# Projection scratch moved to a right-side pool, early load of the feed-forward weights, and retimed attention and normalisation steps in the sandwich layer kernel

A Trainium2 kernel in Tile, reviewed for correctness before it was run.

## The reference

~~~python
import numpy as np
import jax
import jax.numpy as jnp
def _softmax(x, axis=-1):
    return jax.nn.softmax(x, axis=axis)
def _gelu(x):
    return jax.nn.gelu(x, approximate=True)
def _silu(x):
    return jax.nn.silu(x)
def _sigmoid(x):
    return jax.nn.sigmoid(x)
def _layernorm(x, axis=-1, eps=1e-05):
    m = jnp.mean(x, axis=axis, keepdims=True)
    v = jnp.var(x, axis=axis, keepdims=True)
    return (x - m) / jnp.sqrt(v + eps)
def _scatter_add(tgt, idx, src, axis=0):
    return tgt.at[idx].add(src)
def _segment_sum(src, seg, n):
    return jax.ops.segment_sum(src, seg, n)
kernel_name = 'mk_sandwich_d1_jaxref_r4_75e187'
def setup_inputs(seed: int=0):
    np.random.seed(seed)
    _w = jnp.asarray
    def _L0_attn_setup():
        import jax, jax.numpy as jnp
        import numpy as np
        EMBED = 1024
        HEADS = 16
        HEAD_DIM = EMBED // HEADS
        ROT = 64
        B, S = (1, 512)
        MASK_VAL = -1000000000.0
        def _rotate_every_two(x):
            r = jnp.stack((x[..., 1::2], x[..., ::2]), axis=-1)
            return r.reshape(x.shape)
        def _fixed_pos_embedding(seq_len, rot_dim):
            inv_freq = 1.0 / 10000.0 ** (jnp.arange(0, rot_dim, 2, dtype=jnp.float32) / rot_dim)
            t = jnp.arange(seq_len, dtype=jnp.float32)
            sinusoid = jnp.einsum('i,j->ij', t, inv_freq)
            return (jnp.sin(sinusoid), jnp.cos(sinusoid))
        def _apply_rotary(x, sin, cos):
            sin = jnp.repeat(sin[None, :, None, :], 2, axis=3)
            cos = jnp.repeat(cos[None, :, None, :], 2, axis=3)
            return x * cos + _rotate_every_two(x) * sin
        key = jax.random.key(seed)
        ks = jax.random.split(key, 5)
        sc = 0.02
        return {'hidden_states': jax.random.normal(ks[0], (B, S, EMBED), jnp.float32), 'Wq': jax.random.normal(ks[1], (EMBED, EMBED), jnp.float32) * sc, 'Wk': jax.random.normal(ks[2], (EMBED, EMBED), jnp.float32) * sc, 'Wv': jax.random.normal(ks[3], (EMBED, EMBED), jnp.float32) * sc, 'Wo': jax.random.normal(ks[4], (EMBED, EMBED), jnp.float32) * sc}
    _L0_attn_in = _L0_attn_setup()
    def _L0_ffn_setup():
        import jax, jax.numpy as jnp
        import numpy as np
        LORA_RANK = 16
        LORA_ALPHA = 16
        LORA_SCALE = LORA_ALPHA / LORA_RANK
        key = jax.random.key(seed)
        k1, k2, k3, k4, k5 = jax.random.split(key, 5)
        B, S, D_IN, D_OUT, N_LORA, R = (8, 512, 1024, 1024, 3, LORA_RANK)
        std = 1.0 / np.sqrt(D_IN)
        x = jax.random.normal(k1, (B, S, D_IN), dtype=jnp.float32)
        weight = jax.random.truncated_normal(k2, -3.0, 3.0, (D_OUT, D_IN), dtype=jnp.float32) * std
        bias = jax.random.normal(k3, (D_OUT,), dtype=jnp.float32) * 0.01
        lora_A = jax.random.normal(k4, (N_LORA, R, D_IN), dtype=jnp.float32) * std
        lora_B = jax.random.normal(k5, (N_LORA, D_OUT, R), dtype=jnp.float32) * 0.02
        lora_start_indices = jnp.arange(4, dtype=jnp.int64) * 2
        return {'x': x, 'weight': weight, 'bias': bias, 'lora_A': lora_A, 'lora_B': lora_B, 'lora_start_indices': lora_start_indices}
    _L0_ffn_in = _L0_ffn_setup()
    _d = {'L0_attn_hidden_states': _L0_attn_in['hidden_states'], 'L0_attn_Wq': _L0_attn_in['Wq'], 'L0_attn_Wk': _L0_attn_in['Wk'], 'L0_attn_Wv': _L0_attn_in['Wv'], 'L0_attn_Wo': _L0_attn_in['Wo'], 'L0_ffn_weight': _L0_ffn_in['weight'], 'L0_ffn_bias': _L0_ffn_in['bias'], 'L0_ffn_lora_A': _L0_ffn_in['lora_A'], 'L0_ffn_lora_B': _L0_ffn_in['lora_B'], 'L0_ffn_lora_start_indices': _L0_ffn_in['lora_start_indices']}
    _x0 = _d['L0_attn_hidden_states']
    _d['L0_attn_hidden_states'] = jax.random.normal(jax.random.fold_in(jax.random.key(seed), 1), (8, 512, 1024), dtype=_x0.dtype)
    del _x0
    return _d
def reference(L0_attn_hidden_states, L0_attn_Wq, L0_attn_Wk, L0_attn_Wv, L0_attn_Wo, L0_ffn_weight, L0_ffn_bias, L0_ffn_lora_A, L0_ffn_lora_B, L0_ffn_lora_start_indices):
    def _L0_attn_ref(hidden_states, Wq, Wk, Wv, Wo):
        import jax, jax.numpy as jnp
        import numpy as np
        EMBED = 1024
        HEADS = 16
        HEAD_DIM = EMBED // HEADS
        ROT = 64
        B, S = (1, 512)
        MASK_VAL = -1000000000.0
        def _rotate_every_two(x):
            r = jnp.stack((x[..., 1::2], x[..., ::2]), axis=-1)
            return r.reshape(x.shape)
        def _fixed_pos_embedding(seq_len, rot_dim):
            inv_freq = 1.0 / 10000.0 ** (jnp.arange(0, rot_dim, 2, dtype=jnp.float32) / rot_dim)
            t = jnp.arange(seq_len, dtype=jnp.float32)
            sinusoid = jnp.einsum('i,j->ij', t, inv_freq)
            return (jnp.sin(sinusoid), jnp.cos(sinusoid))
        def _apply_rotary(x, sin, cos):
            sin = jnp.repeat(sin[None, :, None, :], 2, axis=3)
            cos = jnp.repeat(cos[None, :, None, :], 2, axis=3)
            return x * cos + _rotate_every_two(x) * sin
        b, s, e = hidden_states.shape
        q = (hidden_states @ Wq).reshape(b, s, HEADS, HEAD_DIM)
        k = (hidden_states @ Wk).reshape(b, s, HEADS, HEAD_DIM)
        v = (hidden_states @ Wv).reshape(b, s, HEADS, HEAD_DIM)
        sin, cos = _fixed_pos_embedding(s, ROT)
        q = jnp.concatenate([_apply_rotary(q[..., :ROT], sin, cos), q[..., ROT:]], axis=-1)
        k = jnp.concatenate([_apply_rotary(k[..., :ROT], sin, cos), k[..., ROT:]], axis=-1)
        q = q.transpose(0, 2, 1, 3)
        k = k.transpose(0, 2, 1, 3)
        v = v.transpose(0, 2, 1, 3)
        logits = jnp.einsum('bhqd,bhkd->bhqk', q, k)
        causal = jnp.tril(jnp.ones((s, s), dtype=bool))[None, None]
        logits = jnp.where(causal, logits, MASK_VAL)
        logits = logits / jnp.sqrt(jnp.float32(HEAD_DIM))
        attn = jax.nn.softmax(logits, axis=-1)
        out = jnp.einsum('bhqk,bhkd->bhqd', attn, v)
        out = out.transpose(0, 2, 1, 3).reshape(b, s, e)
        return out @ Wo
    def _L0_ffn_ref(x, weight, bias, lora_A, lora_B, lora_start_indices):
        import jax, jax.numpy as jnp
        import numpy as np
        LORA_RANK = 16
        LORA_ALPHA = 16
        LORA_SCALE = LORA_ALPHA / LORA_RANK
        y = jnp.einsum('bsd,od->bso', x, weight) + bias
        B = x.shape[0]
        seg = jnp.searchsorted(lora_start_indices, jnp.arange(B), side='right') - 1
        adapter_idx = jnp.clip(seg - 1, 0, lora_A.shape[0] - 1)
        A = lora_A[adapter_idx]
        Bw = lora_B[adapter_idx]
        lo = jnp.einsum('bsr,bor->bso', jnp.einsum('bsd,brd->bsr', x, A), Bw) * LORA_SCALE
        use_lora = (seg > 0)[:, None, None]
        return y + jnp.where(use_lora, lo, jnp.zeros((), dtype=y.dtype))
    x = L0_attn_hidden_states
    x = x + _layernorm(_L0_attn_ref(_layernorm(x, axis=-1), L0_attn_Wq, L0_attn_Wk, L0_attn_Wv, L0_attn_Wo), axis=-1)
    x = x + _layernorm(_L0_ffn_ref(_layernorm(x, axis=-1), L0_ffn_weight, L0_ffn_bias, L0_ffn_lora_A, L0_ffn_lora_B, L0_ffn_lora_start_indices), axis=-1)
    return x
_drawn_inputs = setup_inputs
def setup_inputs(seed=0):
    import zlib
    import numpy as np
    out = dict(_drawn_inputs(seed))
    spreads = {}
    factors = {'L0_ffn_bias': 8.0}
    for name, (base, spread) in spreads.items():
        noise = np.random.default_rng([zlib.crc32(name.encode()), seed]).standard_normal(out[name].shape)
        drawn = base * np.exp(spread * noise) if base else spread * noise
        out[name] = jnp.asarray(drawn.astype(out[name].dtype))
    for name, factor in factors.items():
        out[name] = (out[name] * factor).astype(out[name].dtype)
    return out
~~~

## The kernel before

This version passed the check below.

~~~python
from collections import defaultdict
from contextlib import ExitStack
import concourse.bass as bass
import concourse.tile as tile
from concourse import mybir
from concourse.bass import ts
from concourse.masks import make_identity
from concourse._compat import with_exitstack
F32 = mybir.dt.float32
I32 = mybir.dt.int32
AF = mybir.ActivationFunctionType
ALU = mybir.AluOpType
PSUM = bass.MemoryType.PSUM
DRAM = bass.MemoryType.DRAM
P = 128
B, S, E = 8, 512, 1024
HEADS, HD = 16, 64
NT = S // P
NK = E // P
NH = NK // 2
HT = S // 2
NQUAD = HEADS // 4
HALF = 512
NLORA, RANK = 3, 16
NR = NLORA * RANK
EPS = 1e-5
MASK_VAL = -1e9
PRODUCTS = [
    ("L11", "R11", "a"),
    ("S2", "T2", "b"),
    ("S1", "T1", "c"),
    ("S3", "T3", "b"),
    ("L12", "R21", "a"),
    ("L22", "T4", "d"),
    ("S4", "R22", "c"),
]
NP = len(PRODUCTS)
class Product:
    def __init__(self, nc, pool, tmp, shape, name, mm, dest, extra=None):
        self.nc, self.pool, self.tmp, self.shape, self.name = nc, pool, tmp, shape, name
        self.mm, self.dest, self.extra = mm, dest, extra or {}
        self.acc, self.t = {}, {}
    def product(self, n):
        left, right, a = PRODUCTS[n]
        first = a not in self.acc
        if first:
            self.acc[a] = self.pool.tile(self.shape, F32, tag="acc", name=f"acc{a}_{self.name}")
        self.mm(self.acc[a], left, right, first, self.extra.get(n))
    def _tmp(self, n):
        self.t[n] = self.tmp.tile(self.shape, F32, tag=n, name=f"{n}_{self.name}")
        return self.t[n]
    def drain(self, n):
        nc, t, acc = self.nc, self.t, self.acc
        add = lambda out, x, a: nc.vector.tensor_tensor(out, acc[a], x, op=ALU.add)
        if n == 1:
            nc.scalar.copy(self._tmp("p1"), acc["a"])
        elif n == 2:
            add(self._tmp("u2"), t["p1"], "b")
        elif n == 4:
            add(self._tmp("u3"), t["p1"], "b")
            add(self.dest(1, 1), t["u3"], "c")
        elif n == 5:
            nc.scalar.copy(self.dest(0, 0), acc["a"])
        elif n == 6:
            add(self.dest(1, 0), t["u3"], "d")
        elif n == 7:
            add(self.dest(0, 1), t["u2"], "c")
@with_exitstack
def sandwich_kernel(
    ctx: ExitStack,
    tc: tile.TileContext,
    x: bass.AP,
    wq: bass.AP,
    wk: bass.AP,
    wv: bass.AP,
    wo: bass.AP,
    wf: bass.AP,
    lora_a: bass.AP,
    lora_b: bass.AP,
    bias: bass.AP,
    starts: bass.AP,
    rope: bass.AP,
    lora_idx: bass.AP,
    out: bass.AP,
):
    nc = tc.nc
    ctx.enter_context(tc.manual_schedule())
    const = ctx.enter_context(tc.tile_pool(name="const", bufs=1))
    dram = ctx.enter_context(tc.tile_pool(name="dram", bufs=1, space=DRAM))
    ident = const.tile([P, P], F32, name="ident")
    make_identity(nc, ident)
    eps = const.tile([P, 1], F32, name="eps")
    nc.gpsimd.memset(eps, EPS)
    eps_sd = const.tile([P, 1], F32, name="eps_sd")
    def moments(pool, src, mv, name):
        st = pool.tile([P, 2, 6], F32, tag="bnst", name=f"bnst_{name}")
        for g in range(2):
            nc.vector.bn_stats(st[:, g, :], src[:, ts(g, HALF)])
        nc.vector.bn_aggr(mv, st)
    def rstd_of(pool, var, n, name):
        sd = pool.tile([P, n], F32, tag="sd", name=f"sd_{name}")
        nc.scalar.activation(sd, var, AF.Sqrt, bias=eps, scale=1.0)
        rs = pool.tile([P, n], F32, tag="rstd", name=f"rstd_{name}")
        nc.vector.reciprocal(rs, sd)
        return rs
    def normed(dst, src, mean, rs):
        nc.vector.tensor_scalar(dst, src, mean, rs, op0=ALU.subtract, op1=ALU.mult)
    def left_sums(L, s1, s2, s4):
        L11, L12, L21, L22 = (L[f"L{n}"] for n in ("11", "12", "21", "22"))
        L.update(S1=s1, S2=s2, S3=L21, S4=s4)
        return [
            lambda eng: eng.tensor_tensor(s1, L21, L22, op=ALU.add),
            lambda eng: eng.tensor_tensor(s2, s1, L11, op=ALU.subtract),
            lambda eng: eng.tensor_tensor(L21, L11, L21, op=ALU.subtract),
            lambda eng: eng.tensor_tensor(s4, L12, s2, op=ALU.subtract),
        ]
    def right_sums(eng, R, t1, t2, t3, t4):
        eng.tensor_tensor(t1, R["R12"], R["R11"], op=ALU.subtract)
        eng.tensor_tensor(t2, R["R22"], t1, op=ALU.subtract)
        eng.tensor_tensor(t3, R["R22"], R["R12"], op=ALU.subtract)
        eng.tensor_tensor(t4, R["R21"], t2, op=ALU.subtract)
        R.update(T1=t1, T2=t2, T3=t3, T4=t4)
    attn = [dram.tile([P, NK, S], F32, name=f"attn_{b}") for b in range(B)]
    phase_a = ExitStack()
    streams = ExitStack()
    qkvp = phase_a.enter_context(tc.tile_pool(name="qkv", bufs=2))
    work = phase_a.enter_context(tc.tile_pool(name="work", bufs=2))
    small = phase_a.enter_context(tc.tile_pool(name="small", bufs=4))
    ac = phase_a.enter_context(tc.tile_pool(name="ac", bufs=1))
    ps_p = phase_a.enter_context(tc.tile_pool(name="ps_p", bufs=3, space=PSUM))
    ps_s = phase_a.enter_context(tc.tile_pool(name="ps_s", bufs=1, space=PSUM))
    ps_t = phase_a.enter_context(tc.tile_pool(name="ps_t", bufs=2, space=PSUM))
    ps_v = phase_a.enter_context(tc.tile_pool(name="ps_v", bufs=1, space=PSUM))
    xp = streams.enter_context(tc.tile_pool(name="xp", bufs=4, side="right"))
    xtp = streams.enter_context(tc.tile_pool(name="xtp", bufs=2, side="right"))
    wp = streams.enter_context(tc.tile_pool(name="wp", bufs=2, side="right"))
    xs, rs_x, mv_x = {}, {}, {}
    def load_x(b, t):
        xs[b, t] = xp.tile([P, E], F32, tag="x", name=f"x_{b}_{t}")
        nc.sync.dma_start(out=xs[b, t], in_=x[b, ts(t, P), :])
    def stats_x(b, t):
        if t % 2 == 0:
            mv_x[b, t // 2] = small.tile([P, 2, 2], F32, tag="mv", name=f"mv_{b}_{t}")
        moments(small, xs[b, t], mv_x[b, t // 2][:, t % 2, :], f"{b}_{t}")
    def rstd_x(b, h):
        rs_x[b, h] = rstd_of(small, mv_x[b, h][:, :, 1], 2, f"x{b}_{h}")
    def norm_x(b, t):
        h, c = divmod(t, 2)
        normed(xs[b, t], xs[b, t], mv_x[b, h][:, c, 0:1], rs_x[b, h][:, c : c + 1])
    xr = {}
    def open_xt(b):
        xr[b] = {
            n: xtp.tile([P, NH, HT], F32, tag=n, name=f"{n}_{b}")
            for n in ("R11", "R12", "R21", "R22", "T1", "T2", "T4")
        }
    def transpose_x(b, t, g):
        pt = ps_t.tile([P, NH, P], F32, tag="tp", name=f"ptx_{b}_{t}_{g}")
        for k in range(NH):
            nc.tensor.transpose(pt[:, k, :], xs[b, t][:, ts(NH * g + k, P)], ident)
        return pt
    def keep_xt(b, t, g, pt):
        j, c = divmod(t, 2)
        nc.scalar.copy(xr[b][f"R{g + 1}{j + 1}"][:, :, ts(c, P)], pt)
    def sums_x(b, eng):
        R = xr[b]
        right_sums(eng, R, R["T1"], R["T2"], R["R12"], R["T4"])
    def prepare_x(b):
        ev = defaultdict(list)
        for t in range(NT):
            ev[t].append(lambda t=t: load_x(b, t))
        ev[8].append(lambda: open_xt(b))
        for t in range(NT):
            ev[6 + 2 * t + (t // 2) * 6].append(lambda t=t: stats_x(b, t))
        for h in range(2):
            ev[10 + 10 * h].append(lambda h=h: rstd_x(b, h))
            for c in range(2):
                ev[12 + 10 * h + c].append(lambda h=h, c=c: norm_x(b, 2 * h + c))
        at = [21, 22, 23, 30, 31, 32, 42, 43]
        for n in range(8):
            t, g = divmod(n, 2)
            ev[at[n]].append(("pe", lambda t=t, g=g: transpose_x(b, t, g)))
            ev[at[n]].append(("post", lambda pt, t=t, g=g: keep_xt(b, t, g, pt)))
        ev[46].append(lambda: sums_x(b, nc.gpsimd))
        return ev
    cos = ac.tile([P, S], F32, name="cos")
    sin = ac.tile([P, S], F32, name="sin")
    mask = ac.tile([P, S], F32, name="mask")
    w_in = {"q": wq, "k": wk, "v": wv}
    ws = {}
    def slab_of(n):
        u, w = divmod(n, 3)
        return u, "qkv"[w]
    N_SLABS = 3 * B * NQUAD
    def load_w(n):
        if n >= N_SLABS:
            return
        u, w = slab_of(n)
        raw = wp.tile([P, 2, 2, NH, P], F32, tag="raw", bufs=3, name=f"w{w}_{u}")
        nc.sync.dma_start(out=raw, in_=w_in[w][u % NQUAD])
        ws[n] = {f"L{i + 1}{j + 1}": raw[:, i, j] for i in range(2) for j in range(2)}
    def sums_w(n, eng):
        if n >= N_SLABS:
            return
        u, w = slab_of(n)
        c = wp.tile([P, 3, NH, P], F32, tag="sums", name=f"s{w}_{u}")
        for op in left_sums(ws[n], c[:, 0], c[:, 1], c[:, 2]):
            op(eng)
    heads = {}
    def open_heads(u):
        heads[u] = {
            "q": qkvp.tile([P, 2, S], F32, tag="q", name=f"q_{u}"),
            "k": qkvp.tile([P, 2, S], F32, tag="k", name=f"k_{u}"),
            "v": qkvp.tile([P, NT, 2 * P], F32, tag="v", name=f"v_{u}"),
        }
    def slab(n):
        u, w = slab_of(n)
        R, L = xr[u // NQUAD], ws[n]
        name = f"{w}{u}"
        if w == "v":
            def mm(acc, left, right, first, _):
                for c in range(2):
                    for k in range(NH):
                        nc.tensor.matmul(
                            acc[:, ts(c, P)],
                            lhsT=R[right][:, k, ts(c, P)],
                            rhs=L[left][:, k, :],
                            start=(first and c == 0 and k == 0),
                            stop=True,
                            skip_group_check=True,
                        )
            def dest(i, j):
                return heads[u]["v"][:, 2 * j : 2 * j + 2, ts(i, P)]
            return Product(nc, ps_p, work, [P, HT], name, mm, dest), None
        eo = [work.tile([P, S], F32, tag="eo"[i] + "w", name=f"{'eo'[i]}{name}") for i in range(2)]
        def mm(acc, left, right, first, _):
            for k in range(NH):
                nc.tensor.matmul(
                    acc,
                    lhsT=L[left][:, k, :],
                    rhs=R[right][:, k, :],
                    start=(first and k == 0),
                    stop=True,
                    skip_group_check=True,
                )
        return Product(nc, ps_p, work, [P, HT], name, mm, lambda i, j: eo[i][:, ts(j, HT)]), eo
    def rotate(n, eo, step, m):
        u, w = slab_of(n)
        e, o = eo
        if step == 0:
            for i in range(4):
                m[i] = work.tile([P, S], F32, tag=f"m{i}", bufs=1, name=f"m{i}{w}_{u}")
            nc.vector.tensor_tensor(m[0], e, cos, op=ALU.mult)
            nc.vector.tensor_tensor(m[1], o, sin, op=ALU.mult)
            nc.gpsimd.tensor_tensor(m[0], m[0], m[1], op=ALU.add)
        elif step == 1:
            nc.vector.tensor_tensor(m[2], o, cos, op=ALU.mult)
            nc.vector.tensor_tensor(m[3], e, sin, op=ALU.mult)
            nc.gpsimd.tensor_tensor(m[2], m[2], m[3], op=ALU.add)
        else:
            for c in range(2):
                for h in range(4):
                    r = (h % 2) * HD + c * 32
                    nc.sync.dma_start(
                        out=heads[u][w][r : r + 32, h // 2, :],
                        in_=m[2 * c][h * 32 : (h + 1) * 32, :],
                    )
    class Pair:
        def __init__(self, u, i):
            self.u, self.i = u, i
            self.name = f"{u}_{i}"
            self.pr, self.sm, self.ps = {}, {}, {}
        def scores(self, qbs):
            qT, kT = heads[self.u]["q"], heads[self.u]["k"]
            ps = ps_s.tile([P, 2, S], F32, tag="s", name=f"s_{self.name}_{qbs[0]}")
            at = 0
            for qb in qbs:
                L = (qb + 1) * P
                for j in range(2):
                    r = slice(j * HD, (j + 1) * HD)
                    nc.tensor.matmul(
                        ps[:, j, at : at + L],
                        lhsT=qT[r, self.i, ts(qb, P)],
                        rhs=kT[r, self.i, :L],
                        start=True,
                        stop=True,
                    )
                self.ps[qb] = ps[:, :, at : at + L]
                at += L
        def exps(self, qbs):
            pr = work.tile([P, 2, S], F32, tag="pr", bufs=4, name=f"pr_{self.name}_{qbs[0]}")
            at = 0
            for qb in qbs:
                L = (qb + 1) * P
                v = self.pr[qb] = pr[:, :, at : at + L]
                at += L
                nm = small.tile([P, 2], F32, tag="nm", name=f"nm_{self.name}_{qb}")
                sm = self.sm[qb] = small.tile([P, 2], F32, tag="sm", name=f"sm_{self.name}_{qb}")
                for j in range(2):
                    nc.vector.tensor_tensor_reduce(
                        out=v[:, j, :],
                        in0=self.ps[qb][:, j, :],
                        in1=mask[:, S - L :],
                        scale=-1.0 / HD**0.5,
                        scalar=3.0e38,
                        op0=ALU.add,
                        op1=ALU.min,
                        accum_out=nm[:, j : j + 1],
                    )
                    nc.scalar.activation(
                        v[:, j, :], v[:, j, :], AF.Exp,
                        bias=nm[:, j : j + 1], scale=-1.0, accum_out=sm[:, j : j + 1],
                    )
        def scale(self, qbs):
            for qb in qbs:
                rs = small.tile([P, 2], F32, tag="rs", name=f"rs_{self.name}_{qb}")
                nc.vector.reciprocal(rs, self.sm[qb])
                for j in range(2):
                    v = self.pr[qb][:, j, :]
                    nc.scalar.mul(v, v, rs[:, j : j + 1])
        def transpose(self, qbs):
            if qbs[0] == 0:
                self.pT = [
                    work.tile([P, NT, S], F32, tag="pT", name=f"pT_{self.name}_{j}")
                    for j in range(2)
                ]
            self.pt = []
            for j in range(2):
                pt = ps_t.tile([P, NT, P], F32, tag="tp", name=f"ptp_{self.name}_{qbs[0]}_{j}")
                n = 0
                for qb in qbs:
                    for kb in range(qb + 1):
                        nc.tensor.transpose(pt[:, n, :], self.pr[qb][:, j, ts(kb, P)], ident)
                        n += 1
                self.pt.append(pt)
        def keep(self, qbs):
            for j in range(2):
                copy = nc.scalar.copy if j == 0 else nc.vector.tensor_copy
                if qbs[0] == 0:
                    copy(self.pT[j][:, 0, 0 : 2 * P], self.pt[j][:, 0:2, :])
                    copy(self.pT[j][:, 1, P : 2 * P], self.pt[j][:, 2, :])
                else:
                    (qb,) = qbs
                    copy(self.pT[j][:, : qb + 1, ts(qb, P)], self.pt[j][:, : qb + 1, :])
        def values(self):
            v = heads[self.u]["v"]
            self.po = po = ps_v.tile([P, S], F32, tag="v", name=f"po_{self.name}")
            for kb in range(NT):
                for j in range(2):
                    c = (2 * self.i + j) * HD
                    nc.tensor.matmul(
                        po[j * HD : (j + 1) * HD, kb * P :],
                        lhsT=v[:, kb, c : c + HD],
                        rhs=self.pT[j][:, kb, kb * P :],
                        start=(kb == 0),
                        stop=(kb == NT - 1),
                    )
        def store(self):
            b, quad = divmod(self.u, NQUAD)
            ao = work.tile([P, S], F32, tag="ao", name=f"ao_{self.name}")
            nc.vector.tensor_copy(ao, self.po)
            nc.sync.dma_start(out=attn[b][:, 2 * quad + self.i, :], in_=ao)
        def events(self):
            A, B2, C = (0, 1), (2,), (3,)
            return {
                0: [("pe", lambda: self.scores(A)), ("post", lambda _: self.exps(A))],
                2: [("pe", lambda: self.scores(B2)), ("post", lambda _: self.exps(B2))],
                3: [lambda: self.scale(A)],
                4: [
                    ("pe", lambda: self.transpose(A)), ("post", lambda _: self.keep(A)),
                    ("pe", lambda: self.scores(C)), ("post", lambda _: self.exps(C)),
                ],
                5: [lambda: self.scale(B2)],
                6: [("pe", lambda: self.transpose(B2)), ("post", lambda _: self.keep(B2))],
                7: [lambda: self.scale(C)],
                8: [("pe", lambda: self.transpose(C)), ("post", lambda _: self.keep(C))],
                10: [("pe", self.values), ("post", lambda _: self.store())],
            }
    U = B * NQUAD
    events = defaultdict(list)
    PER = 3 * NP
    def run(tick, filler):
        evs = events.pop(tick, [])
        got = []
        for e in evs:
            if isinstance(e, tuple) and e[0] == "pe":
                got.append(e[1]())
        if filler:
            filler()
        got = iter(got)
        for e in evs:
            if not isinstance(e, tuple):
                e()
            elif e[0] == "post":
                e[1](next(got))
    def add(at, evs):
        for k, v in evs.items():
            events[at + k] += v
    pending = []
    def unit_filler(u, base):
        fill = {}
        for w in range(3):
            n = 3 * u + w
            cell = {}
            def go(p, n=n, w=w, cell=cell):
                if p == 0:
                    if w == 0:
                        open_heads(u)
                    cell["s"], cell["eo"] = slab(n)
                    load_w(n + 2)
                cell["s"].product(p)
                if p == 0:
                    while pending:
                        pending.pop()()
                if p:
                    cell["s"].drain(p)
                if p == 1:
                    sums_w(n + 1, nc.gpsimd)
                if p == NP - 1:
                    pending.append(lambda: cell["s"].drain(NP))
                    if cell["eo"] is not None:
                        m = {}
                        for k in range(3):
                            events[base + w * NP + NP + 1 + k].append(
                                lambda k=k: rotate(n, cell["eo"], k, m)
                            )
            for p in range(NP):
                fill[w * NP + p] = lambda p=p, go=go: go(p)
        return fill
    nc.scalar.activation(eps_sd, eps, AF.Sqrt)
    for t in range(NT):
        load_x(0, t)
        if t == 1:
            load_w(0)
    load_w(1)
    nc.sync.dma_start(out=cos, in_=rope[0])
    nc.sync.dma_start(out=sin, in_=rope[1])
    nc.gpsimd.memset(mask, 0.0)
    nc.gpsimd.affine_select(
        out=mask[:, S - P :], in_=mask[:, S - P :], compare_op=ALU.is_ge, fill=MASK_VAL,
        base=0, pattern=[[-1, P]], channel_multiplier=1,
    )
    sums_w(0, nc.gpsimd)
    open_xt(0)
    for t in range(NT):
        mv = small.tile([P, 2], F32, tag="mv0", name=f"mv0_{t}")
        moments(small, xs[0, t], mv, f"0_{t}")
        rs = rstd_of(small, mv[:, 1:2], 1, f"x0_{t}")
        normed(xs[0, t], xs[0, t], mv[:, 0:1], rs)
        for g in range(2):
            keep_xt(0, t, g, transpose_x(0, t, g))
    sums_x(0, nc.vector)
    fill = unit_filler(0, -PER)
    for k in range(PER):
        run(k - PER, fill[k])
    NS = 2 * B
    aT = {}
    def blocks(s):
        b, t = divmod(s, 2)
        return b, (t, t + 2)
    def load_slab(s):
        b, tt = blocks(s)
        aT[s] = ap.tile([P, NK, 2, P], F32, tag="aT", bufs=2, name=f"aT_{s}")
        for j in range(2):
            nc.sync.dma_start(out=aT[s][:, :, j, :], in_=attn[b][:, :, ts(tt[j], P)])
    def sums(pool, t, tag, name, eng):
        R = {f"R{g + 1}{j + 1}": t[:, ts(g, NH), j, :] for g in range(2) for j in range(2)}
        c = pool.tile([P, 4, NH, P], F32, tag=tag, name=f"{tag}_{name}")
        right_sums(eng, R, c[:, 0], c[:, 1], c[:, 2], c[:, 3])
        return R
    for u in range(U):
        base = u * PER
        b, quad = divmod(u, NQUAD)
        add(base, Pair(u, 0).events())
        add(base + 10, Pair(u, 1).events())
        if quad == 0 and b + 1 < B:
            add(base, prepare_x(b + 1))
        if u + 1 < U:
            fill = unit_filler(u + 1, base)
            for k in range(PER):
                run(base + k, fill[k])
        else:
            while pending:
                pending.pop()()
            streams.close()
            wop = tc.alloc_tile_pool(name="wo", bufs=1, side="right")
            ap = tc.alloc_tile_pool(name="ap", bufs=1, side="right")
            def load_halves(pool, src, name):
                W = {}
                for n in ("L11", "L21", "L22", "L12"):
                    W[n] = pool.tile([P, NH, HALF], F32, name=f"{name}_{n}")
                    nc.sync.dma_start(out=W[n], in_=src[int(n[1]) - 1, int(n[2]) - 1])
                s = [pool.tile([P, NH, HALF], F32, name=f"{name}_{n}") for n in ("S1", "S2", "S4")]
                return W, left_sums(W, *s)
            Wo, wo_sums = load_halves(wop, wo, "wo")
            load_slab(0)
            aR = {0: sums(ap, aT[0], "aS", 0, nc.gpsimd)}
            for op in wo_sums:
                op(nc.gpsimd)
            for k in range(PER + 1):
                run(base + k, None)
    assert not events, sorted(events)
    phase_a.close()
    with ExitStack() as a:
        wfp = a.enter_context(tc.tile_pool(name="wf", bufs=1))
        lc = a.enter_context(tc.tile_pool(name="lc", bufs=1))
        big = a.enter_context(tc.tile_pool(name="big", bufs=1))
        rows = a.enter_context(tc.tile_pool(name="rows", bufs=2))
        small = a.enter_context(tc.tile_pool(name="small2", bufs=6))
        tmp = a.enter_context(tc.tile_pool(name="tmp2", bufs=1))
        ps_p = a.enter_context(tc.tile_pool(name="ps_p2", bufs=4, space=PSUM))
        ps_t = a.enter_context(tc.tile_pool(name="ps_t2", bufs=2, space=PSUM))
        ps_h = a.enter_context(tc.tile_pool(name="ps_h", bufs=1, space=PSUM))
        xin, xT, o = {}, {}, {}
        def load_xin(s):
            b, tt = blocks(s)
            for j in range(2):
                xin[s, j] = rows.tile([P, E], F32, tag="xr", name=f"xr_{s}_{j}")
                nc.sync.dma_start(out=xin[s, j], in_=x[b, ts(tt[j], P), :])
        Wf, wf_sums = load_halves(wfp, wf, "wf")
        load_xin(0)
        la_sb = lc.tile([P, NK, HD], F32, name="la_sb")
        nc.gpsimd.memset(la_sb, 0.0)
        nc.sync.dma_start(out=la_sb[:, :, 0:NR], in_=lora_a.rearrange("(k p) r -> p k r", p=P))
        lb_sb = lc.tile([P, E], F32, name="lb_sb")
        nc.gpsimd.memset(lb_sb, 0.0)
        nc.sync.dma_start(out=lb_sb[0:NR, :], in_=lora_b)
        nc.sync.dma_start(out=lb_sb[HD : HD + NR, :], in_=lora_b)
        nc.sync.dma_start(out=lb_sb[NR : NR + 1, :], in_=bias)
        lbd = lc.tile([P, HALF], F32, name="lbd")
        nc.gpsimd.tensor_tensor(lbd, lb_sb[:, 0:HALF], lb_sb[:, HALF:E], op=ALU.subtract)
        idx_sb = lc.tile([P, B + 2], F32, name="idx_sb")
        nc.sync.dma_start(out=idx_sb, in_=lora_idx)
        st_i = lc.tile([P, 4], I32, name="st_i")
        nc.sync.dma_start(out=st_i, in_=starts.to_broadcast([P, 4]))
        st_f = lc.tile([P, 4], F32, name="st_f")
        nc.vector.tensor_copy(st_f, st_i)
        le = lc.tile([P, 4, B], F32, name="le")
        for n in range(4):
            nc.vector.tensor_scalar(
                le[:, n, :], idx_sb[:, 2:], st_f[:, n : n + 1], None, op0=ALU.is_ge
            )
        sel = lc.tile([P, B], F32, name="sel")
        low = lc.tile([P, B], F32, name="low")
        nc.vector.tensor_scalar(low, le[:, 0, :], -1.0, 2.0, op0=ALU.mult, op1=ALU.add)
        nc.vector.tensor_tensor(low, low, le[:, 1, :], op=ALU.mult)
        nc.vector.tensor_tensor(low, low, le[:, 0, :], op=ALU.add)
        nc.vector.tensor_scalar(sel, le[:, 3, :], 3.0, None, op0=ALU.add)
        nc.vector.tensor_tensor(sel, sel, low, op=ALU.subtract)
        nc.vector.tensor_tensor(sel, sel, le[:, 2, :], op=ALU.mult)
        nc.vector.tensor_tensor(sel, sel, low, op=ALU.add)
        nc.vector.tensor_scalar(sel, sel, idx_sb[:, 0:1], None, op0=ALU.is_equal)
        hts = {}
        def attn_out(s):
            o[s] = [rows.tile([P, E], F32, tag="o", bufs=4, name=f"o_{s}_{j}") for j in range(2)]
            def mm(acc, left, right, first, _):
                for k in range(NH):
                    nc.tensor.matmul(
                        acc, lhsT=aR[s][right][:, k, :], rhs=Wo[left][:, k, :],
                        start=(first and k == 0), stop=True, skip_group_check=True,
                    )
            dest = lambda i, j: o[s][j][:, ts(i, HALF)]
            return Product(nc, ps_p, tmp, [P, HALF], f"o{s}", mm, dest)
        ys = {}
        def feed_forward(s):
            ys[s] = [rows.tile([P, E], F32, tag="y", name=f"y_{s}_{j}") for j in range(2)]
            R, ht = xT[s], hts[s]
            lora = {
                2: (1, lb_sb[:, HALF:E]), 4: (0, lb_sb[:, 0:HALF]),
                5: (0, lb_sb[:, HALF:E]), 6: (1, lbd),
            }
            def mm(acc, left, right, first, extra):
                for k in range(NH):
                    nc.tensor.matmul(
                        acc, lhsT=R[right][:, k, :], rhs=Wf[left][:, k, :],
                        start=(first and k == 0), stop=True, skip_group_check=True,
                    )
                if extra:
                    j, rhs = extra
                    nc.tensor.matmul(
                        acc, lhsT=ht[:, ts(j, P)], rhs=rhs,
                        start=False, stop=True, skip_group_check=True,
                    )
            dest = lambda i, j: ys[s][j][:, ts(i, HALF)]
            return Product(nc, ps_p, tmp, [P, HALF], f"f{s}", mm, dest, lora)
        st = {}
        def stats(key, src, h, j, mv):
            if (key, j) not in st:
                st[key, j] = small.tile([P, 2, 6], F32, tag="bnst", name=f"bn_{key}_{j}")
            nc.vector.bn_stats(st[key, j][:, h, :], src[:, ts(h, HALF)])
        def rstd(key):
            mv = small.tile([P, 2, 2], F32, tag="mv", name=f"mv_{key}")
            for j in range(2):
                nc.vector.bn_aggr(mv[:, j, :], st.pop((key, j)))
            return mv, rstd_of(small, mv[:, :, 1], 2, key)
        xn = {}
        def ln_o(s):
            for j in range(2):
                for h in range(2):
                    stats(f"o{s}", o[s][j], h, j, None)
            mv, rs = rstd(f"o{s}")
            for j in range(2):
                normed(o[s][j], o[s][j], mv[:, j, 0:1], rs[:, j : j + 1])
                nc.gpsimd.tensor_tensor(o[s][j], o[s][j], xin[s, j], op=ALU.add)
        def ln_x(s):
            for j in range(2):
                for h in range(2):
                    stats(f"x{s}", o[s][j], h, j, None)
            mv, rs = rstd(f"x{s}")
            for j in range(2):
                xn[s, j] = rows.tile([P, E], F32, tag="xn", name=f"xn_{s}_{j}")
                normed(xn[s, j], o[s][j], mv[:, j, 0:1], rs[:, j : j + 1])
        x1t = {}
        def transpose_x1(s, j, g):
            if (s not in x1t):
                x1t[s] = big.tile([P, NK, 2, P], F32, tag="xT", name=f"xT_{s}")
            pt = ps_t.tile([P, NH, P], F32, tag="tp", name=f"ptf_{s}_{j}_{g}")
            for k in range(NH):
                nc.tensor.transpose(pt[:, k, :], xn[s, j][:, ts(NH * g + k, P)], ident)
            return pt
        def keep_x1(s, j, g, pt):
            nc.scalar.copy(x1t[s][:, ts(g, NH), j, :], pt)
        def lora_in(s):
            ph = ps_h.tile([P, 2 * P], F32, tag="h", name=f"ph_{s}")
            for k in range(NK):
                r = (k % 2) * HD
                nc.tensor.matmul(
                    ph[r : r + HD, :], lhsT=la_sb[:, k, :], rhs=x1t[s][:, k, :, :],
                    start=(k < 2), stop=(k >= NK - 2),
                )
            return ph
        def lora_keep(s, ph):
            b = s // 2
            hts[s] = lc.tile([P, 2 * P], F32, tag="ht", bufs=2, name=f"ht_{s}")
            nc.vector.tensor_scalar(
                hts[s], ph, sel[:, b : b + 1], idx_sb[:, 1:2], op0=ALU.mult, op1=ALU.add
            )
        def finish(s, j):
            b, tt = blocks(s)
            y = ys[s][j]
            mv = small.tile([P, 2], F32, tag="mvy", name=f"mvy_{s}_{j}")
            moments(small, y, mv, f"y{s}_{j}")
            rs = rstd_of(small, mv[:, 1:2], 1, f"y{s}_{j}")
            last = s == NS - 1 and j == 1
            for h in range(2 if last else 1):
                c = ts(h, HALF) if last else slice(0, E)
                normed(y[:, c], y[:, c], mv[:, 0:1], rs)
                eng = nc.vector if h else nc.gpsimd
                eng.tensor_tensor(y[:, c], y[:, c], o[s][j][:, c], op=ALU.add)
                nc.sync.dma_start(out=out[b, ts(tt[j], P), c], in_=y[:, c])
        for n, op in enumerate(wf_sums):
            events[4 + n].append(lambda op=op: op(nc.vector))
        order = [("o", 0)]
        for s in range(NS):
            if s + 1 < NS:
                order.append(("o", s + 1))
            order.append(("f", s))
        pending = []
        for g, (kind, s) in enumerate(order):
            base = g * NP
            if kind == "o":
                events[base + NP].append(lambda s=s: ln_o(s))
                events[base + NP + 2].append(lambda s=s: ln_x(s))
                at = base + NP + 4 if s == 0 else base + 2 * NP + (0 if s + 1 < NS else 0)
                for n in range(4):
                    j, gg = divmod(n, 2)
                    events[at + n // 2].append(("pe", lambda s=s, j=j, gg=gg: transpose_x1(s, j, gg)))
                    events[at + n // 2].append(("post", lambda pt, s=s, j=j, gg=gg: keep_x1(s, j, gg, pt)))
                events[at + 2].append(("pe", lambda s=s: lora_in(s)))
                events[at + 2].append(("post", lambda ph, s=s: lora_keep(s, ph)))
                events[at + 2].append(
                    lambda s=s: xT.__setitem__(s, sums(big, x1t[s], "xS", s, nc.gpsimd))
                )
                if s + 1 < NS:
                    events[base].append(lambda s=s: load_slab(s + 1))
                    events[base + 3].append(lambda s=s: load_xin(s + 1) if s == 0 else None)
                    if s:
                        events[base + NP + 3].append(lambda s=s: load_xin(s + 1))
                    nxt = base + NP + (0 if s == 0 else 3)
                    events[nxt - 1].append(
                        lambda s=s: aR.__setitem__(s + 1, sums(ap, aT[s + 1], "aS", s + 1, nc.gpsimd))
                    )
            else:
                events[base + NP - 1].append(lambda s=s: finish(s, 0))
                events[base + NP].append(lambda s=s: finish(s, 1))
        for g, (kind, s) in enumerate(order):
            base = g * NP
            cell = {}
            for p in range(NP):
                def fill(p=p):
                    if p == 0:
                        cell["p"] = attn_out(s) if kind == "o" else feed_forward(s)
                    cell["p"].product(p)
                    if p == 0:
                        while pending:
                            pending.pop()()
                    else:
                        cell["p"].drain(p)
                    if p == NP - 1:
                        c = cell["p"]
                        pending.append(lambda: c.drain(NP))
                if kind == "f" and s == NS - 1 and p == 0:
                    while pending:
                        pending.pop()()
                    for k in sorted(k for k in events if k < base + 3):
                        run(k, None)
                run(base + p, fill)
        while pending:
            pending.pop()()
        for k in sorted(events):
            run(k, None)
    ap.release()
    wop.release()
_OUTS = [((B, S, E), "float32")]
def _shape_constants():
    import numpy as np
    inv_freq = np.float32(1.0) / np.power(
        np.float32(10000.0), np.arange(0, HD, 2, dtype=np.float32) / np.float32(HD)
    )
    ang = np.arange(S, dtype=np.float32)[:, None] * inv_freq[None, :]
    rope = np.stack([np.tile(np.cos(ang).T, (4, 1)), np.tile(np.sin(ang).T, (4, 1))])
    idx = np.zeros((P, B + 2), np.float32)
    idx[:, 0] = -1
    for r in (0, HD):
        idx[r : r + NR, 0] = np.arange(NR) // RANK + 2
    idx[NR, 1] = 1
    idx[:, 2:] = np.arange(B)[None, :]
    return rope.astype(np.float32), idx
def kernel(
    L0_attn_hidden_states,
    L0_attn_Wq,
    L0_attn_Wk,
    L0_attn_Wv,
    L0_attn_Wo,
    L0_ffn_weight,
    L0_ffn_bias,
    L0_ffn_lora_A,
    L0_ffn_lora_B,
    L0_ffn_lora_start_indices,
):
    import numpy as np
    import concourse.bacc as bacc
    from concourse.bass_utils import run_bass_kernel_spmd
    def by_quads(w):
        w = np.asarray(w).reshape(2, NH, P, NQUAD, 2, P)
        return w.transpose(3, 2, 4, 0, 1, 5)
    def even_odd(w):
        w = np.asarray(w).reshape(E, NQUAD, 4, HD // 2, 2)
        return w.transpose(0, 1, 4, 2, 3).reshape(E, E)
    def by_halves(w):
        return np.asarray(w).reshape(2, NH, P, 2, HALF).transpose(3, 0, 2, 1, 4)
    rope, idx = _shape_constants()
    given = {
        "x": L0_attn_hidden_states,
        "wq": by_quads(even_odd(L0_attn_Wq)),
        "wk": by_quads(even_odd(L0_attn_Wk)),
        "wv": by_quads(L0_attn_Wv),
        "wo": by_halves(L0_attn_Wo),
        "wf": by_halves(np.asarray(L0_ffn_weight).T),
        "lora_a": np.asarray(L0_ffn_lora_A).reshape(NR, E).T,
        "lora_b": np.asarray(L0_ffn_lora_B).transpose(0, 2, 1).reshape(NR, E),
        "bias": np.asarray(L0_ffn_bias).reshape(1, E),
        "starts": np.asarray(L0_ffn_lora_start_indices).reshape(1, 4),
        "rope": rope,
        "lora_idx": idx,
    }
    nc = bacc.Bacc("TRN2", target_bir_lowering=False, num_devices=1, dynamic_dma_scratch_size=1024)
    arrays, args = {}, []
    for name, a in given.items():
        a = np.ascontiguousarray(a)
        arrays[f"in_{name}_dram"] = a
        args.append(
            nc.dram_tensor(
                f"in_{name}_dram", a.shape, mybir.dt.from_np(a.dtype), kind="ExternalInput"
            ).ap()
        )
    for i, (shape, dtype) in enumerate(_OUTS):
        args.append(
            nc.dram_tensor(
                f"out_{i}_dram", shape, mybir.dt.from_np(np.dtype(dtype)), kind="ExternalOutput"
            ).ap()
        )
    with tile.TileContext(nc) as tc:
        sandwich_kernel(tc, *args)
    r = run_bass_kernel_spmd(nc, [arrays], core_ids=[0])
    return r.results[0]["out_0_dram"]
~~~

## The change

The projection temporaries move from `work` into a new right-side pool `pw`, which closes with the other streaming pools before the last attention unit. The room this frees lets the feed-forward weights load during that unit instead of after it, in a pool that lives on the right side until the end of the kernel. The Strassen sums of those weights are cut into one slice per K-block and spread over ticks 2 to 12 of the second phase. The second head pair's value matmul moves one tick later, the x transposes move to other ticks, and the first batch's layernorm runs one tile ahead of its transposes.

~~~diff
--- before.py
+++ after.py
@@ -24,8 +24,9 @@
 NLORA, RANK = 3, 16
 NR = NLORA * RANK
 EPS = 1e-5
 MASK_VAL = -1e9
+ALL = slice(None)
 PRODUCTS = [
     ("L11", "R11", "a"),
     ("S2", "T2", "b"),
     ("S1", "T1", "c"),
@@ -108,12 +109,12 @@
     def left_sums(L, s1, s2, s4):
         L11, L12, L21, L22 = (L[f"L{n}"] for n in ("11", "12", "21", "22"))
         L.update(S1=s1, S2=s2, S3=L21, S4=s4)
         return [
-            lambda eng: eng.tensor_tensor(s1, L21, L22, op=ALU.add),
-            lambda eng: eng.tensor_tensor(s2, s1, L11, op=ALU.subtract),
-            lambda eng: eng.tensor_tensor(L21, L11, L21, op=ALU.subtract),
-            lambda eng: eng.tensor_tensor(s4, L12, s2, op=ALU.subtract),
+            lambda eng, k=ALL: eng.tensor_tensor(s1[:, k], L21[:, k], L22[:, k], op=ALU.add),
+            lambda eng, k=ALL: eng.tensor_tensor(s2[:, k], s1[:, k], L11[:, k], op=ALU.subtract),
+            lambda eng, k=ALL: eng.tensor_tensor(L21[:, k], L11[:, k], L21[:, k], op=ALU.subtract),
+            lambda eng, k=ALL: eng.tensor_tensor(s4[:, k], L12[:, k], s2[:, k], op=ALU.subtract),
         ]
     def right_sums(eng, R, t1, t2, t3, t4):
         eng.tensor_tensor(t1, R["R12"], R["R11"], op=ALU.subtract)
         eng.tensor_tensor(t2, R["R22"], t1, op=ALU.subtract)
@@ -133,8 +134,9 @@
     ps_v = phase_a.enter_context(tc.tile_pool(name="ps_v", bufs=1, space=PSUM))
     xp = streams.enter_context(tc.tile_pool(name="xp", bufs=4, side="right"))
     xtp = streams.enter_context(tc.tile_pool(name="xtp", bufs=2, side="right"))
     wp = streams.enter_context(tc.tile_pool(name="wp", bufs=2, side="right"))
+    pw = streams.enter_context(tc.tile_pool(name="pw", bufs=2, side="right"))
     xs, rs_x, mv_x = {}, {}, {}
     def load_x(b, t):
         xs[b, t] = xp.tile([P, E], F32, tag="x", name=f"x_{b}_{t}")
         nc.sync.dma_start(out=xs[b, t], in_=x[b, ts(t, P), :])
@@ -174,9 +176,9 @@
         for h in range(2):
             ev[10 + 10 * h].append(lambda h=h: rstd_x(b, h))
             for c in range(2):
                 ev[12 + 10 * h + c].append(lambda h=h, c=c: norm_x(b, 2 * h + c))
-        at = [21, 22, 23, 30, 31, 32, 42, 43]
+        at = [20, 22, 23, 30, 32, 33, 41, 43]
         for n in range(8):
             t, g = divmod(n, 2)
             ev[at[n]].append(("pe", lambda t=t, g=g: transpose_x(b, t, g)))
             ev[at[n]].append(("post", lambda pt, t=t, g=g: keep_xt(b, t, g, pt)))
@@ -229,10 +231,10 @@
                             skip_group_check=True,
                         )
             def dest(i, j):
                 return heads[u]["v"][:, 2 * j : 2 * j + 2, ts(i, P)]
-            return Product(nc, ps_p, work, [P, HT], name, mm, dest), None
-        eo = [work.tile([P, S], F32, tag="eo"[i] + "w", name=f"{'eo'[i]}{name}") for i in range(2)]
+            return Product(nc, ps_p, pw, [P, HT], name, mm, dest), None
+        eo = [pw.tile([P, S], F32, tag="eo"[i] + "w", name=f"{'eo'[i]}{name}") for i in range(2)]
         def mm(acc, left, right, first, _):
             for k in range(NH):
                 nc.tensor.matmul(
                     acc,
@@ -241,15 +243,15 @@
                     start=(first and k == 0),
                     stop=True,
                     skip_group_check=True,
                 )
-        return Product(nc, ps_p, work, [P, HT], name, mm, lambda i, j: eo[i][:, ts(j, HT)]), eo
+        return Product(nc, ps_p, pw, [P, HT], name, mm, lambda i, j: eo[i][:, ts(j, HT)]), eo
     def rotate(n, eo, step, m):
         u, w = slab_of(n)
         e, o = eo
         if step == 0:
             for i in range(4):
-                m[i] = work.tile([P, S], F32, tag=f"m{i}", bufs=1, name=f"m{i}{w}_{u}")
+                m[i] = pw.tile([P, S], F32, tag=f"m{i}", bufs=1, name=f"m{i}{w}_{u}")
             nc.vector.tensor_tensor(m[0], e, cos, op=ALU.mult)
             nc.vector.tensor_tensor(m[1], o, sin, op=ALU.mult)
             nc.gpsimd.tensor_tensor(m[0], m[0], m[1], op=ALU.add)
         elif step == 1:
@@ -372,9 +374,9 @@
                 5: [lambda: self.scale(B2)],
                 6: [("pe", lambda: self.transpose(B2)), ("post", lambda _: self.keep(B2))],
                 7: [lambda: self.scale(C)],
                 8: [("pe", lambda: self.transpose(C)), ("post", lambda _: self.keep(C))],
-                10: [("pe", self.values), ("post", lambda _: self.store())],
+                10 + self.i: [("pe", self.values), ("post", lambda _: self.store())],
             }
     U = B * NQUAD
     events = defaultdict(list)
     PER = 3 * NP
@@ -440,15 +442,19 @@
         base=0, pattern=[[-1, P]], channel_multiplier=1,
     )
     sums_w(0, nc.gpsimd)
     open_xt(0)
-    for t in range(NT):
-        mv = small.tile([P, 2], F32, tag="mv0", name=f"mv0_{t}")
-        moments(small, xs[0, t], mv, f"0_{t}")
-        rs = rstd_of(small, mv[:, 1:2], 1, f"x0_{t}")
-        normed(xs[0, t], xs[0, t], mv[:, 0:1], rs)
-        for g in range(2):
-            keep_xt(0, t, g, transpose_x(0, t, g))
+    first = {}
+    for t in range(NT + 1):
+        if t < NT:
+            mv = small.tile([P, 2], F32, tag="mv0", name=f"mv0_{t}")
+            moments(small, xs[0, t], mv, f"0_{t}")
+            first[t] = mv, rstd_of(small, mv[:, 1:2], 1, f"x0_{t}")
+        if t:
+            mv, rs = first[t - 1]
+            normed(xs[0, t - 1], xs[0, t - 1], mv[:, 0:1], rs)
+            for g in range(2):
+                keep_xt(0, t - 1, g, transpose_x(0, t - 1, g))
     sums_x(0, nc.vector)
     fill = unit_filler(0, -PER)
     for k in range(PER):
         run(k - PER, fill[k])
@@ -492,17 +498,18 @@
                 s = [pool.tile([P, NH, HALF], F32, name=f"{name}_{n}") for n in ("S1", "S2", "S4")]
                 return W, left_sums(W, *s)
             Wo, wo_sums = load_halves(wop, wo, "wo")
             load_slab(0)
+            wfp = tc.alloc_tile_pool(name="wf", bufs=1, side="right")
+            Wf, wf_sums = load_halves(wfp, wf, "wf")
             aR = {0: sums(ap, aT[0], "aS", 0, nc.gpsimd)}
             for op in wo_sums:
                 op(nc.gpsimd)
             for k in range(PER + 1):
                 run(base + k, None)
     assert not events, sorted(events)
     phase_a.close()
     with ExitStack() as a:
-        wfp = a.enter_context(tc.tile_pool(name="wf", bufs=1))
         lc = a.enter_context(tc.tile_pool(name="lc", bufs=1))
         big = a.enter_context(tc.tile_pool(name="big", bufs=1))
         rows = a.enter_context(tc.tile_pool(name="rows", bufs=2))
         small = a.enter_context(tc.tile_pool(name="small2", bufs=6))
@@ -515,9 +522,8 @@
             b, tt = blocks(s)
             for j in range(2):
                 xin[s, j] = rows.tile([P, E], F32, tag="xr", name=f"xr_{s}_{j}")
                 nc.sync.dma_start(out=xin[s, j], in_=x[b, ts(tt[j], P), :])
-        Wf, wf_sums = load_halves(wfp, wf, "wf")
         load_xin(0)
         la_sb = lc.tile([P, NK, HD], F32, name="la_sb")
         nc.gpsimd.memset(la_sb, 0.0)
         nc.sync.dma_start(out=la_sb[:, :, 0:NR], in_=lora_a.rearrange("(k p) r -> p k r", p=P))
@@ -647,9 +653,10 @@
                 eng = nc.vector if h else nc.gpsimd
                 eng.tensor_tensor(y[:, c], y[:, c], o[s][j][:, c], op=ALU.add)
                 nc.sync.dma_start(out=out[b, ts(tt[j], P), c], in_=y[:, c])
         for n, op in enumerate(wf_sums):
-            events[4 + n].append(lambda op=op: op(nc.vector))
+            for k in range(NH):
+                events[2 + (NH * n + k) * 11 // 16].append(lambda op=op, k=k: op(nc.vector, k))
         order = [("o", 0)]
         for s in range(NS):
             if s + 1 < NS:
                 order.append(("o", s + 1))
@@ -707,8 +714,9 @@
         while pending:
             pending.pop()()
         for k in sorted(events):
             run(k, None)
+    wfp.release()
     ap.release()
     wop.release()
 _OUTS = [((B, S, E), "float32")]
 def _shape_constants():
~~~

## The check

The check is the build for the chip, then a run in the instruction-level simulator with its race detector on. The run must end, and the outputs must be finite and agree with the reference within bounds. The ways it can end:

A. it passes
B. a data race: two accesses to the same memory (SBUF, PSUM or DRAM) that nothing orders, a PSUM bank conflict among them
C. a semaphore race: a wait that different increments can meet, or an increment or clear that is not ordered with a wait and can change what the wait sees
D. deadlock or hang: instructions wait on each other for ever, whether the build finds the cycle, the simulator stops, or the run times out
E. NaN or inf turns up in an output or on the way
F. wrong values: finite, but they differ from the reference by more than the check allows
G. a read of memory that was never written or still holds another tile's data, or an access out of bounds
H. the build refuses the kernel: no space, an operand or instruction that the hardware rules do not allow, or a check of the builder such as low-precision accumulation
I. the chip stops the program with an error

## The review, before the run

**SBUF space.** This carries the most risk, because `wfp` now coexists with the attention pools.
- Bytes per partition, left side during the last unit: const 576, qkv 24576, work 36864 (`pr` 16384, `pT` 16384, `ao` 4096), small about 1152, ac 6144. The sum is about 69312.
- Right side: wo 57344, ap 24576, wf 57344. The sum is 139264, so the total is about 208576.
- The second phase of the passing version already held about 215040 (left 133120 with wf, right 81920). It holds the same total now, only split differently.
- The streaming phase total is unchanged at about 202432.

**Pool order.** `pw` opens last in `streams`, so it closes first. The releases run `wfp`, `ap`, `wop`, which is last in, first out. The tag `aS` is added to `ap` after `wfp` opens. The earlier version likewise filled `wop` after opening `ap`, so pool sizes are settled late.

**`pw` after `streams.close()`.** The last users of `pw` are the final v-slab `drain(NP)` and `rotate` of the last k slab. The drain is flushed by `while pending` just before the close. The rotate runs at ticks 15 to 17 of the iteration before. No later code touches `pw`. The Wf loads land on old `wp` and `pw` bytes, and every accessor of those bytes is earlier in program order. Tile therefore inserts backward waits only, and no cycle can form on the sync queue.

**Value matmul at `10 + self.i`.** Pair 1 now runs at base+21, which is tick 0 of the next unit.
- `run` issues "pe" events before the filler, so the read of `heads[u]["v"]` precedes `open_heads(u+2)`, which reuses that slot (bufs=2). The first write to the new v comes in the w=2 slab, from tick 14 on.
- `pT` (two slots) is next written by `keep(A)` at tick 4.
- `ps_v` (one bank) is emptied by `store` in the same tick. The next value matmul is at tick 10.
- "pe" and "post" stay paired in list order when the next pair's scores share the tick.
- The last unit loops over `range(PER + 1)`, so base+21 is run and `assert not events` holds.

**`ps_t`, two slots.** A third "tp" tile within one tick would hold PE until a copy frees a slot, because in code order the copies come after all PE work. Pair transposes take two slots at ticks 4, 6, 8, 14, 16 and 18 modulo 21. The new `at` list modulo 21 is 20, 1, 2, 9, 11, 12, 20, 1. The sets are disjoint. PSUM still uses 3+2+2+1 = 8 banks.

**x preparation order.** The norms run at ticks 12, 13, 22 and 23. The transposes of tiles 0 to 3 start at 20, 23, 32 and 41. The last copy is at 43 and `sums_x` is at 46. The first consumer is at tick 63. The `xr` slot being reused was last read two units earlier.

**First-batch loop.** `first[t]` holds `mv` and `rs` for one extra trip, and `small` has four buffers per tag. Each transpose is followed at once by its copy.

**`left_sums` slices.** `k=ALL` reproduces the old operation. An integer `k` gives [P, 512] operands of equal shape. The map `2 + (NH * n + k) * 11 // 16` is monotone and ends at tick 12, so every slice keeps its order, including the in-place L21 after S1 has read it. The first feed-forward product is at tick 14, because the order is o0, o1, f0. The lambda binds both `op` and `k`.

**Numerics.** The arithmetic and its operand order are the same as in the passing version. No new uninitialised read appears.

The place that deserves the least trust is `wfp` stacked on the right while phase A is still open. The byte count and the program order close it.

Chances: A 93%, B 1.5%, C 0.5%, D 1.5%, E 0.5%, F 0.5%, G 1%, H 1.3%, I 0.2%.

Forecast: A.

## The result

The version passed the check.

## An earlier try

An earlier version of this change failed with a data race:

~~~text
PsumBankConflict: PSUM bank conflict (core 0): PE WRITE(s_0_0_1_454) and the earlier PE WRITE(s_0_0_1_454) both use PSUM bank 5, partitions 0-31, and nothing orders them: the earlier instruction is PE instruction #145 and engine PE is only synchronized with PE instructions through #120. PSUM collision: two Tensor Engine matmuls from different row tiles (stationary operands at SBUF partitions 0 and 64, tiling mode 64x128) write the same PSUM bank quadrant (partitions 0-127 and 0-127) without ordering. The PE array runs different row tiles of one tiling mode concurrently; on trn2 this is NRT error 1004 (PSUM_COLLISION) at 4 or more fp32 columns per matmul and silently wrong sums at 1-2 columns. Order the two with a semaphore wait, or put them on different banks. (neuron-cc's scheduler fences such pairs, in a pass concourse does not run; Tile serializes the accesses to each PSUM bank.)
[cut]
~~~

From that version to this one:

~~~diff
--- before.py
+++ after.py
@@ -131,6 +131,7 @@
     ps_p = phase_a.enter_context(tc.tile_pool(name="ps_p", bufs=3, space=PSUM))
     ps_s = phase_a.enter_context(tc.tile_pool(name="ps_s", bufs=1, space=PSUM))
     ps_t = phase_a.enter_context(tc.tile_pool(name="ps_t", bufs=2, space=PSUM))
+    ps_v = phase_a.enter_context(tc.tile_pool(name="ps_v", bufs=1, space=PSUM))
     xp = streams.enter_context(tc.tile_pool(name="xp", bufs=4, side="right"))
     xtp = streams.enter_context(tc.tile_pool(name="xtp", bufs=2, side="right"))
     wp = streams.enter_context(tc.tile_pool(name="wp", bufs=2, side="right"))
@@ -270,20 +271,23 @@
             self.u, self.i = u, i
             self.name = f"{u}_{i}"
             self.pr, self.sm, self.ps = {}, {}, {}
-        def scores(self, order):
+        def scores(self, qbs):
             qT, kT = heads[self.u]["q"], heads[self.u]["k"]
-            ps = ps_s.tile([P, 3, S], F32, tag="s", name=f"s_{self.name}_{order[0][0]}")
-            for qb, j, bank, at in order:
+            ps = ps_s.tile([P, 2, S], F32, tag="s", name=f"s_{self.name}_{qbs[0]}")
+            at = 0
+            for qb in qbs:
                 L = (qb + 1) * P
-                r = slice(j * HD, (j + 1) * HD)
-                self.ps[qb, j] = ps[:, bank, at : at + L]
-                nc.tensor.matmul(
-                    self.ps[qb, j],
-                    lhsT=qT[r, self.i, ts(qb, P)],
-                    rhs=kT[r, self.i, :L],
-                    start=True,
-                    stop=True,
-                )
+                for j in range(2):
+                    r = slice(j * HD, (j + 1) * HD)
+                    nc.tensor.matmul(
+                        ps[:, j, at : at + L],
+                        lhsT=qT[r, self.i, ts(qb, P)],
+                        rhs=kT[r, self.i, :L],
+                        start=True,
+                        stop=True,
+                    )
+                self.ps[qb] = ps[:, :, at : at + L]
+                at += L
         def exps(self, qbs):
             pr = work.tile([P, 2, S], F32, tag="pr", bufs=4, name=f"pr_{self.name}_{qbs[0]}")
             at = 0
@@ -293,10 +297,10 @@
                 at += L
                 nm = small.tile([P, 2], F32, tag="nm", name=f"nm_{self.name}_{qb}")
                 sm = self.sm[qb] = small.tile([P, 2], F32, tag="sm", name=f"sm_{self.name}_{qb}")
-                for j in (1, 0):
+                for j in range(2):
                     nc.vector.tensor_tensor_reduce(
                         out=v[:, j, :],
-                        in0=self.ps[qb, j],
+                        in0=self.ps[qb][:, j, :],
                         in1=mask[:, S - L :],
                         scale=-1.0 / HD**0.5,
                         scalar=3.0e38,
@@ -341,7 +345,7 @@
                     copy(self.pT[j][:, : qb + 1, ts(qb, P)], self.pt[j][:, : qb + 1, :])
         def values(self):
             v = heads[self.u]["v"]
-            self.po = po = ps_t.tile([P, S], F32, tag="tp", name=f"po_{self.name}")
+            self.po = po = ps_v.tile([P, S], F32, tag="v", name=f"po_{self.name}")
             for kb in range(NT):
                 for j in range(2):
                     c = (2 * self.i + j) * HD
@@ -359,18 +363,13 @@
             nc.sync.dma_start(out=attn[b][:, 2 * quad + self.i, :], in_=ao)
         def events(self):
             A, B2, C = (0, 1), (2,), (3,)
-            three = [(1, 0, 2, 0), (2, 1, 1, 0), (2, 0, 0, 0), (0, 1, 1, 3 * P), (0, 0, 0, 3 * P),
-                     (1, 1, 2, 2 * P)]
             return {
-                0: [
-                    ("pe", lambda: self.scores(three)),
-                    ("post", lambda _: [self.exps(A), self.exps(B2)]),
-                ],
+                0: [("pe", lambda: self.scores(A)), ("post", lambda _: self.exps(A))],
+                2: [("pe", lambda: self.scores(B2)), ("post", lambda _: self.exps(B2))],
                 3: [lambda: self.scale(A)],
                 4: [
                     ("pe", lambda: self.transpose(A)), ("post", lambda _: self.keep(A)),
-                    ("pe", lambda: self.scores([(3, 0, 0, 0), (3, 1, 1, 0)])),
-                    ("post", lambda _: self.exps(C)),
+                    ("pe", lambda: self.scores(C)), ("post", lambda _: self.exps(C)),
                 ],
                 5: [lambda: self.scale(B2)],
                 6: [("pe", lambda: self.transpose(B2)), ("post", lambda _: self.keep(B2))],
~~~

## Which parts matter

Each of these was run through the same check:

- the change without its part at lines 233 to 251 (from `return Product(nc, ps_p, work, [P, HT], name, mm, dest), None`) of the kernel before: was refused by the build ("ValueError: Not enough space for pool "wf" with 56 kb per partition, max_allocated=0 in MemoryType.SB. There was 53.15625 kb per partition left /   Pool allocated at kernel.py:502 /   line 791, in kernel: sandwich_kernel(tc, *args)")

## Why

**Space.** This is the one place where a run with a part left out decides. With the projection scratch still in `work`, the build refuses pool "wf": it needs 56 kb per partition and 53.15625 kb are left. The part left out covers `p1`, `u2`, `u3` (1 KiB each, two buffers: 6 KiB), `ew` and `ow` (2 KiB each, two buffers: 8 KiB) and `m0` to `m3` (2 KiB each, one buffer: 8 KiB), 22 KiB in all.

`phase_a` stays open through the last attention unit, so scratch in `work` still occupies the left side when `wfp` opens. In `pw` it goes with `streams.close()`. That leaves about 75.2 KiB for 56 KiB, with about 19 KiB to spare.

**Old bytes under Wf.** By the pool sizes, `wfp` covers ground that `wp` and `pw` held. Every user of those bytes comes earlier in code order. The rotation of the last k slab runs at ticks 15 to 17 of the preceding unit, and `while pending: pending.pop()()` flushes the last drain just before the close. The waits Tile adds to the Wf loads therefore point backward. Closing `streams` and loading Wf ahead of that flush would be the slip to fear (not run).

**PSUM.** The earlier try shows how thin the margin is in `scores`. Its list `three` held `(1, 0, 2, 0)` and `(1, 1, 2, 2 * P)`: query block 1 of both heads, written to bank 2 of the tile. The two heads' stationary operands start at partitions 0 and 64, so they are different row tiles, and the detector found nothing that orders the two writes.

This version writes `ps[:, j, at : at + L]`. One `j` plane is 512 fp32, a whole bank, so each bank receives only one row tile. The Trainium skill, "PSUM — Partial Sum Buffer", states that different row tiles must not write one bank at the same time. The value matmuls do share a bank between heads, but they split it by output partitions (`po[j * HD : (j + 1) * HD, kb * P :]`), and the same page allows that for column tiles.

**Value matmul at `10 + self.i`.** The second pair's matmul lands on base+21, tick 0 of the next unit. `run` issues "pe" events before the filler, so `heads[u]["v"]` is read before the filler opens the heads two units on. `pT` is next written at tick 4, and `ps_v` is next used at tick 10. For the last unit `range(PER + 1)` reaches base+21.

**Transpose slots.** `ps_t` has two buffers. Pair transposes take both at ticks 4, 6, 8, 14, 16 and 18 of a unit. The new `at` list falls on 20, 1, 2, 9, 11 and 12, with 20 and 1 each again one unit later. A shared tick would put a third first write ahead of the copies that free a slot, since copies are "post" events (not run).

**Sliced sums.** `2 + (NH * n + k) * 11 // 16` never decreases and ends at 12. For each `k`, S1 is formed before L21 is overwritten, and S4 after S2. The first feed-forward group begins at tick 14. Events that slipped past their product would leave matmuls reading sums not yet formed (not run).

**First batch.** Each tile's mean and rstd are kept in `first[t]`, and every `small` tag has four buffers for four tiles.

The evidence does not settle whether each retiming is needed, or whether the kernel became faster. Apart from the space and the score layout, the account rests on reading the code.

## On a chip

The pass says nothing about whether the new tick placement keeps the engines busier on a chip, since nothing shown times it. The chip's penalty for a PSUM collision, error 1004 or wrong data, is stated by the Trainium skill, "PSUM — Partial Sum Buffer"; that the score layout avoids it rests on the code and on the race detector alone.

## The review in hindsight

The forecast was right. The step that decided it was the byte count for the moment when `wfp` coexists with the attention pools: "The sum is 139264, so the total is about 208576", set against the 215040 of a second phase that had already been built.

The left-out run bears this out. Adding the 22 KiB of scratch back to that total gives 231104 bytes, more than the whole 224 KiB of a partition, and the build did refuse it.

The review did not work out that case itself, so it did not say that the move to `pw` is what makes the early load possible. That is an omission in emphasis, not an error.

On PSUM it counted banks ("3+2+2+1 = 8 banks") but did not ask which row tile writes which bank in `scores`. The diff leaves that method alone and the version before had passed, so nothing was missed.

The slot check for `ps_t` and the order check for the value matmul were done with tick numbers and agree with the code.

## What to carry to other kernels

When a load is moved earlier, add up per partition every pool alive at that moment on both sides; scratch that has finished its work but sits in a pool that closes later still counts, and here 22 KiB of it decided whether the kernel built. When small-K matmuls from different partition halves share a PSUM tile, list the row tile and the bank of each one: two row tiles of one tiling mode in the same bank quadrant with nothing ordering them is a conflict even though a single engine issues both.
